# A change to a kernel

A Trainium2 kernel in raw Bass. Each change is traced through the code before it is run; then its result is given, and at the end why.

## The inputs

The reference program's inputs, by name, type and shape:

~~~text
x: float32 [16, 128, 256]
ctx_1024: float32 [16, 128, 256]
g_xattn: float32 [1]
g_ffn: float32 [1]
L0_xattn_wq: float32 [256, 256]
L0_xattn_bq: float32 [256]
L0_xattn_wk: float32 [256, 256]
L0_xattn_bk: float32 [256]
L0_xattn_wv: float32 [256, 256]
L0_xattn_bv: float32 [256]
L0_xattn_wo: float32 [256, 256]
L0_xattn_bo: float32 [256]
L0_ffn_ln_gamma: float32 [256]
L0_ffn_ln_beta: float32 [256]
L0_ffn_Wr: float32 [8, 256]
L0_ffn_W12: float32 [8, 2048, 256]
L0_ffn_W3: float32 [8, 256, 1024]
~~~

## The kernel

This version passes the check below. Parts that the changes do not touch are left out, as marked.

~~~python
from contextlib import ExitStack
import concourse.bass as bass
from concourse import mybir
F32 = mybir.dt.float32
F32R = mybir.dt.float32r
BF16 = mybir.dt.bfloat16
F16 = mybir.dt.float16
I32 = mybir.dt.int32
U32 = mybir.dt.uint32
ALU = mybir.AluOpType
ACT = mybir.ActivationFunctionType
AX_X = mybir.AxisListType.X
P = 128
SEQS, T, D = 16, 128, 256
H, HD = 16, 16
DC = D // P
SB = 2
XCUT = (0, 2, 6, 11, 16)
NSB = SEQS // SB
GH = 4
GPS = H // GH
NG = SB * GPS
E, K, FF = 8, 2, 1024
TOKENS = SEQS * T
CAP = -(-(-(-TOKENS * K * 5 // 4)) // E)
CT = CAP // P
ROW = D + E + 1
# ... lines 28 to 42 left out
LATE = 1.0e6
def gated_block(nc, x, ctxT, gates, biases, wqT, wkT, wvT, woT, bo, gamma, beta, wrT, w12T, w3T, out):
    with ExitStack() as top:
        def sem(name):
            return top.enter_context(nc.semaphore(name))
        def sb(stack, name, shape, dt):
            return stack.enter_context(nc.sbuf_tensor(name, shape, dt))
        buf = nc.dram_tensor("expert_rows", (E * CAP, ROW), F32).ap()
# ... lines 51 to 58 left out
        pa = ExitStack()
# ... lines 60 to 63 left out
        mv_all = sb(pa, "mv_all", [P, SEQS, 2], F32)
        rs_all = sb(pa, "rs_all", [P, SEQS], F32)
        ve_all = sb(pa, "ve_all", [P, SEQS], F32)
# ... lines 67 to 69 left out
        qS = [sb(pa, f"qS{i}", [P, HP, SB * T], F32R) for i in range(2)]
        q0 = qS[0][:, 0:2 * DC, :].rearrange("p (s c) t -> p s c t", s=2)
# ... lines 72 to 78 stand in the diff
        pT = [sb(pa, f"pT{i}", [P, 2, GH, T], F16) for i in range(2)]
        osum = sb(pa, "osum", [P, 8, HD], F32)
# ... lines 81 to 95 left out
        tg = sb(pa, "tg", [P, 2], F32)
        identb = sb(pa, "identb", [P, P], BF16)
# ... lines 98 to 106 stand in the diff
        mhalf = sb(pa, "mhalf", [P, SEQS], F32)
        xr = [sb(pa, f"xr{i}", [P, SB, ROW], F32) for i in range(2)]
        xnT = sb(pa, "xnT", [P, DC, SB * T], F32)
        st2 = sb(pa, "st2", [P, SB, 6], F32)
        mv2 = sb(pa, "mv2", [P, SB, 2], F32)
# ... lines 112 to 114 left out
        lgs = sb(pa, "lgs", [P, SB, E], F32)
        lex = sb(pa, "lex", [P, SB, E], F32)
# ... lines 117 to 131 stand in the diff
        many = sb(pa, "many", [P, E], F32)
        many_e = sb(pa, "many_e", [P, E], F32)
# ... lines 134 to 152 left out
        bank = [top.enter_context(nc.psum_tensor(f"bank{i}", [P, 512], F32)) for i in range(8)]
        S, Tb, O = bank[0:2], bank[2:4], bank[4:6]
        Xo, Xp = bank[6], bank[7]
# ... lines 156 to 158 left out
        ld_x = [sem(f"ld_x{i}") for i in range(len(XCUT) - 1)]
        ld_ctx = [sem(f"ld_ctx{i}") for i in range(2)]
        ld_wq, ld_wk, ld_wv, ld_wo, ld_wr = (sem(n) for n in ("ld_wq", "ld_wk", "ld_wv", "ld_wo", "ld_wr"))
        ld_b, ld_g, ld_c = sem("ld_b"), sem("ld_g"), sem("ld_c")
        ld_pad, st_x2 = sem("ld_pad"), sem("st_x2")
        ld_st = [sem(f"ld_st{i}") for i in range(2)]
        ld_rows = [sem(f"ld_rows{i}") for i in range(2)]
        ld_rows_rest = sem("ld_rows_rest")
        const_mem, pool_chain = sem("const_mem"), sem("pool_chain")
        pad_ok, ident_ok, const_ok, bias_ok = sem("pad_ok"), sem("ident_ok"), sem("const_ok"), sem("bias_ok")
        gates_ok, pool_ln1, pool_xbo = sem("gates_ok"), sem("pool_ln1"), sem("pool_xbo")
        dve_st, dve_mv1, dve_xn1 = sem("dve_st"), sem("dve_mv1"), sem("dve_xn1")
        pool_xc, pool_xn1 = sem("pool_xc"), sem("pool_xn1")
        pe_xT, act_xT, pe_q, act_qh, pe_k, act_kh = (sem(n) for n in ("pe_xT", "act_xT", "pe_q", "act_qh", "pe_k", "act_kh"))
# ... lines 173 to 179 stand in the diff
        dve_st2, dve_mv2, pool_rs2, pool_xg, pool_xr, dve_xg, dve_xr, pool_tok = (sem(n) for n in (
            "dve_st2", "dve_mv2", "pool_rs2", "pool_xg", "pool_xr", "dve_xg", "dve_xr", "pool_tok"))
        pe_x2T, act_x2T, pe_lg, dve_lg, dve_r, dve_c, act_ex = (sem(n) for n in ("pe_x2T", "act_x2T", "pe_lg", "dve_lg", "dve_r", "dve_c", "act_ex"))
        pool_sent = sem("pool_sent")
        dve_lgs, dve_mem, dve_wp, pe_rk, dve_rk, dve_idx = (sem(n) for n in ("dve_lgs", "dve_mem", "dve_wp", "pe_rk", "dve_rk", "dve_idx"))
        scattered = [sem(f"scattered{i}") for i in range(2)]
        pe_cnt, dve_cnt, flag_ok = sem("pe_cnt"), sem("dve_cnt"), sem("flag_ok")
        act_wh, dve_wl = sem("act_wh"), sem("dve_wl")
        pe_bT, act_bh, dve_bl = sem("pe_bT"), sem("act_bh"), sem("dve_bl")
        pe_gu, act_sil, dve_h, act_hh, dve_hl = (sem(n) for n in ("pe_gu", "act_sil", "dve_h", "act_hh", "dve_hl"))
        dve_passed, pool_passed = sem("dve_passed"), sem("pool_passed")
        pe_out, dve_ysc = sem("pe_out"), sem("dve_ysc")
# ... lines 192 to 200 stand in the diff
            return ((flags >> e) & 1) > 0
        def x_tile(i):
# ... lines 203 to 205 left out
        def _(sp):
# ... lines 207 to 233 left out
            def stack_keys(par, part, half):
                for h in range(2):
                    r = part * SR + h * HD
                    sp.dma_start(kS[par][r:r + HD, :, h, :].bitcast(F32).rearrange("d (c a) t -> d c a t", c=DC),
                                 kD[half].rearrange("(a h d) c t -> h d c a t", h=2, d=HD)[h]).then_inc(ld_k, 16)
# ... lines 239 to 241 left out
            def stack(n, par):
# ... lines 243 to 253 left out
                sp.wait_ge(dve_ql, n + 1)
                sp.dma_start(qD[1], q2[:, 1, :, :].bitcast(F32)).then_inc(sent_ql, 16)
                sp.wait_ge(sent_qh, 16 * n)
                stack_queries(par, 0, 0)
# ... lines 258 to 272 stand in the diff
                sp.wait_ge(dve_x2, SB * n + SB)
                sp.dma_start(out[0:TOKENS, :].rearrange("(i p) d -> p i d", p=P)[:, bass.ds(n * SB, SB), :],
                             x_all[:, bass.ds(n * SB * D, SB * D)].rearrange("p (i d) -> p i d", d=D)).then_inc(st_x2, 16)
# ... lines 276 to 290 stand in the diff
            load_stage(0, w12T[0, 0:P, :])
            load_stage(1, w12T[0, P:2 * P, :])
# ... lines 293 to 296 left out
            def load_rows(e, par):
                sp.dma_start(rows[par][:, :, :], buf[bass.ds(e * CAP, CAP), :].rearrange("(c p) w -> p c w", p=P))\
# ... lines 299 to 335 left out
        def _(pool):
# ... lines 337 to 341 left out
            pool.memset(ident32[:, :], 0.0).then_inc(const_mem, 1)
            pool.memset(identb[:, :], 0.0).then_inc(const_mem, 1)
            pool.memset(causal[:, :, :], 0.0).then_inc(const_mem, 1)
            pool.memset(before[:, :], 1.0).then_inc(const_mem, 1)
            pool.memset(padrow[:, :, :], 0.0).then_inc(const_mem, 1)
# ... lines 347 to 354 stand in the diff
            def rstd1(a, b):
                pool.wait_ge(dve_mv1, b)
                then(pool.tensor_scalar(ve_all[:, a:b], mv_all[:, a:b, 1], EPS, None, ALU.add))
                pool.tensor_tensor(rs_all[:, a:b], ve_all[:, a:b], mhalf[:, a:b], ALU.pow).then_inc(pool_ln1, 1)
            pool.affine_select(out=identb[:, :], in_=identb[:, :], compare_op=ALU.not_equal, fill=1.0, base=0,
                               pattern=[[-1, P]], channel_multiplier=1).then_inc(const_ok, 1)
            pool.affine_select(out=causal[:, :, :], in_=causal[:, :, :], compare_op=ALU.is_ge, fill=NEG, base=0,
                               pattern=[[0, GH], [-1, T]], channel_multiplier=1).then_inc(const_ok, 1)
            pool.affine_select(out=before[:, :], in_=before[:, :], compare_op=ALU.is_ge, fill=0.0, base=-1,
                               pattern=[[1, P]], channel_multiplier=-1).then_inc(const_ok, 1)
            rstd1(0, SB)
# ... lines 366 to 372 stand in the diff
            for e in range(E):
# ... lines 374 to 395 stand in the diff
                pool.tensor_tensor(xbo[par][:, :, :], x_all[:, bass.ds(n * SB * D, SB * D)].rearrange("p (i d) -> p i d", d=D),
                                   tbo[:, :].unsqueeze(1).to_broadcast([P, SB, D]), ALU.add).then_inc(pool_xbo, 1)
            def normalize_inputs(n):
                pool.wait_ge(pe_xT, n)
                seqs = bass.ds(n * SB, SB)
                pool.tensor_tensor(xn1[:, :, :], x_all[:, bass.ds(n * SB * D, SB * D)].rearrange("p (i d) -> p i d", d=D),
                                   mv_all[:, seqs, 0].unsqueeze(2).to_broadcast([P, SB, D]), ALU.subtract).then_inc(pool_xc, 1)
# ... lines 403 to 405 left out
            def norm2(m, j):
                i = SB * m + j
                pool.wait_ge(dve_mv2, i + 1).then_inc(pool_passed, 1)
                pool.tensor_scalar(lnv[:, j:j + 1], mv2[:, j, 1:2], 1.0 + EPS, EPS * EPS, ALU.mult, ALU.add).then_inc(pool_rs2, 1)
                pool.wait_ge(pool_rs2, 2 * i + 1)
                pool.tensor_tensor(lnr[:, j:j + 1], lnv[:, j:j + 1], mhalf[:, 0:1], ALU.pow).then_inc(pool_rs2, 1)
            def normalize2(m, mpar, j, reuse):
# ... lines 413 to 418 left out
                pool.wait_ge(pool_xg, 3 * i + 1)
                pool.tensor_tensor(r, r, lnr[:, j:j + 1].to_broadcast([P, D]), ALU.mult).then_inc(pool_xg, 1)
                pool.wait_ge(pool_xg, 3 * i + 2)
                pool.tensor_tensor(r, r, gab[:, :], ALU.mult).then_inc(pool_xg, 1)
                pool.wait_ge(pool_xg, 3 * i + 3)
                pool.tensor_tensor(r, r, beb[:, :], ALU.add).then_inc(pool_xr, 1)
            def token_numbers(m, mpar):
                if isinstance(m, int) and m == NSB - 1:
                    pool.wait_ge(dve_xr, SB).then_inc(pool_passed, 1)
                pool.tensor_copy(xr[mpar][:, :, D + E:ROW].bitcast(I32), tokid[:, bass.ds(m * SB, SB)].unsqueeze(2)).then_inc(pool_tok, 1)
            def dispatch(m, mpar):
                pool.wait_ge(pool_tok, m + 1).then_inc(pool_passed, 1)
                pool.wait_ge(dve_wp, m + 1).then_inc(pool_passed, 1)
                pool.wait_ge(dve_idx, m + 1).then_inc(pool_passed, 1)
                for r in range(K):
                    for j in range(SB):
                        c = r * SB + j
                        pool.indirect_dma_start(out=buf, out_offset=bass.IndirectOffsetOnAxis(slotu[mpar][:, c:c + 1], 0),
# ... lines 437 to 447 stand in the diff
                        normalize2(n - 1, 1 - par, 0, reuse)
                if prev1:
# ... lines 450 to 457 stand in the diff
            pool.wait_ge(dve_bo, 1)
            pool.wait_ge(gates_ok, 1)
# ... lines 460 to 473 stand in the diff
            body(NSB - 1, 1, True, True, True, False, False, NSB // 2 - 1)
# ... lines 475 to 484 left out
            def add_tile(e, par, c, done):
                pool.wait_ge(dve_ysc, CT * e + c + 1).then_inc(pool_passed, 1)
                pool.indirect_dma_start(out=out, out_offset=bass.IndirectOffsetOnAxis(rows[par][:, c, D + E:ROW].bitcast(U32), 0),
                                        in_=ysc[par][:, c, :], in_offset=None, bounds_check=TOKENS + CAP - 1,
                                        oob_is_err=True, compute_op=ALU.add).then_inc(done, 16)
# ... lines 490 to 507 left out
        def _(act):
# ... lines 509 to 516 left out
            def input_columns(n):
                act.wait_ge(pe_xT, n + 1)
                act.activation(xT[:, :, :], Xp[:, :].rearrange("p (c t) -> p c t", c=DC), ACT.Copy, scale=HD ** -0.5).then_inc(act_xT, 1)
            def queries(n, halves, bank):
                act.wait_ge(pe_q, n + 1)
                if not (isinstance(n, int) and n < 2):
                    act.wait_ge(sent_qh, 16 * (n - 1))
                for t in range(DC):
                    act.activation(halves[:, 0, t, :], bank[:, t * SB * T:(t + 1) * SB * T], ACT.Identity, bias=bq4[:, t:t + 1])\
                       .then_inc(act_qh, 1)
            def keys(n, bank):
                act.wait_ge(pe_k, n + 1)
                if isinstance(n, int) and n == 1:
                    for half in ld_km:
                        act.wait_ge(half, KM)
                elif not isinstance(n, int) or n > 1:
                    act.wait_ge(sent_kh, 16 * (n - 1))
                for t in range(DC):
                    act.activation(k2[:, 0, t, :], bank[:, t * SB * T:(t + 1) * SB * T], ACT.Identity, bias=bqkv[:, 1, t:t + 1])\
                       .then_inc(act_kh, 1)
# ... lines 537 to 548 stand in the diff
            def exps(G, g, early):
                act.wait_ge(dve_max, G + 1)
                if not early:
                    act.wait_ge(pe_t, G - 1)
                for h in range(GH):
                    ins = act.activation(p32[g % 2][:, h, :], S[g % 2][:, h * T:(h + 1) * T], ACT.Exp, bias=nm[g % 2][:, h:h + 1])
                ins.then_inc(act_exp, 1)
            def high_probs(G, g, early):
                act.wait_ge(pe_t, G + 1)
                if not early:
                    act.wait_ge(pe_pv, G - 1)
                act.activation(pT[g % 2][:, 0, :, :], Tb[g % 2][:, :].rearrange("p (h t) -> p h t", h=GH), ACT.Copy, scale=PSCALE).then_inc(act_hi, 1)
            def body(n, par, prev1, prev2, cur, nxt):
                for g in range(NG):
# ... lines 563 to 590 stand in the diff
            act.wait_ge(ident_ok, 1)
            act.activation(kM[:, 1, :, :].rearrange("p h (a t) -> p (h a) t", t=P),
                           ident32[:, :].unsqueeze(1).to_broadcast([P, 2 * H, P]), ACT.Copy, scale=0.0).then_inc(km_zero, 1)
# ... lines 594 to 606 stand in the diff
            body(NSB - 1, 1, True, True, True, False)
            for g in range(2):
                high_probs(NG * NSB - 2 + g, g, False)
                if g == 0:
                    output_columns(SEQS - 2, Xp)
            x2_columns(NSB - 2, Xo)
            output_columns(SEQS - 1, Xp)
# ... lines 614 to 692 left out
        def _(dve):
# ... lines 694 to 701 left out
            def normalize_inputs(n):
                if not (isinstance(n, int) and n == 0):
                    dve.wait_ge(pe_xT, n)
                for j in range(SB):
                    i = SB * n + j
                    dve.tensor_scalar(xn1[:, j, :], x_tile(i), mv_all[:, bass.ds(i, 1), 0], rs_all[:, bass.ds(i, 1)],
                                      ALU.subtract, ALU.mult).then_inc(dve_xn1, 1)
            def stats2(m, j):
                i = SB * m + j
                dve.wait_ge(dve_x2, i + 1)
                dve.bn_stats(st2[:, j, :], x_tile(i)).then_inc(dve_st2, 1)
                dve.wait_ge(dve_st2, i + 1).then_inc(dve_passed, 1)
                dve.bn_aggr(mv2[:, j, :], st2[:, j, :]).then_inc(dve_mv2, 1)
            def normalize2(j):
                m, mpar = NSB - 1, (NSB - 1) % 2
                i = SB * m + j
                dve.wait_ge(pool_rs2, 2 * i + 2)
                if j == 0:
                    dve.wait_ge(scattered[mpar], 16 * K * SB * (m // 2))
                r = xr[mpar][:, j, 0:D]
                dve.scalar_tensor_tensor(r, x_tile(i), mv2[:, j, 0:1], gab[:, :], ALU.subtract, ALU.mult).then_inc(dve_xg, 1)
                dve.wait_ge(dve_xg, j + 1)
                dve.scalar_tensor_tensor(r, r, lnr[:, j:j + 1], beb[:, :], ALU.mult, ALU.add).then_inc(dve_xr, 1)
# ... lines 725 to 737 left out
            def sum_exps(m):
                dve.wait_ge(act_ex, m + 1)
                dve.tensor_reduce(lsm[:, :], lex[:, :, :], AX_X, ALU.add).then_inc(dve_r, 1)
            def guard_sum(m):
                dve.wait_ge(dve_r, R_CHAIN * m + 1)
                dve.tensor_scalar(lse[:, :], lsm[:, :], 1e-12, None, ALU.add).then_inc(dve_r, 1)
# ... lines 744 to 752 stand in the diff
                    ins = dve.max_index(topi[:, j, :], top8[:, j, :], lgc[:, j, :])
                ins.then_inc(dve_c, 1)
            def pick_experts(m):
                dve.wait_ge(dve_c, C_CHAIN * m + 2)
                dve.tensor_tensor(pick[:, :, :, :], iota8[:, :].unsqueeze(1).unsqueeze(1).to_broadcast([P, K, SB, E]),
# ... lines 758 to 767 stand in the diff
                shift_logits(m)
            def all_probs(m, mpar):
# ... lines 770 to 776 stand in the diff
                pick_experts(m)
                members(m)
# ... lines 779 to 800 stand in the diff
                dve.wait_ge(pe_s, G + 1)
                dve.tensor_reduce(nm[g % 2][:, :], S[g % 2][:, :].rearrange("p (h t) -> p h t", t=T), AX_X, ALU.max, negate=True)\
                   .then_inc(dve_max, 1)
            def low_probs(G, g):
                dve.wait_ge(act_hi, G + 1)
                dve.scalar_tensor_tensor(pT[g % 2][:, 1, :, :], Tb[g % 2][:, :].rearrange("p (h t) -> p h t", h=GH), PSCALE,
                                         pT[g % 2][:, 0, :, :], ALU.mult, ALU.subtract).then_inc(dve_lo, 1)
            def heads_out(kk, k, early):
# ... lines 809 to 814 left out
                dve.reciprocal(orec[k % 2], ob[:, :, 3 * HD]).then_inc(dve_rec, 1)
# ... lines 816 to 847 left out
            def body(half, par, prev1, prev2, prev3, cur, nxt):
                n = 2 * half + par
                HPS = 2 * SB
                for g in range(NG):
                    G = NG * n + g
                    routed = n - 2 if prev2 else None
# ... lines 854 to 877 left out
                    if g < 2 and cur and not prev1:
                        stats1(*XCUT[2 + g:4 + g])
                    if g in (1, 3) and prev1:
# ... lines 881 to 883 left out
                    if g in (5, 7) and cur:
# ... lines 885 to 892 stand in the diff
                        members(routed)
                        gate_columns(routed, par)
                    if g in (2, 6) and prev1:
                        stats2(n - 1, g // 4)
                    if g == 7 and prev2:
                        slots(routed, par, Xo)
            def zero_keys(part, half):
                dve.tensor_scalar(kM[:, part, half * H // 2:(half + 1) * H // 2, :].rearrange("p h (a t) -> p (h a) t", t=P),
                                  ident32[:, :].unsqueeze(1).to_broadcast([P, H, P]), 0.0, None, ALU.mult).then_inc(km_zero, 1)
            def zero_stack(half):
                dve.tensor_scalar(kS[0][:, half * HP // 2:(half + 1) * HP // 2, :, :].rearrange("p h e (a t) -> p (h e a) t", t=P),
                                  ident32[:, :].unsqueeze(1).to_broadcast([P, H, P]), 0.0, None, ALU.mult).then_inc(ks_zero[0], 1)
# ... lines 905 to 920 left out
            dve.wait_ge(pe_bo, 1)
            dve.tensor_tensor(bob[:, :], bob[:, :], Tb[0][:, 0:D], ALU.add).then_inc(dve_bo, 1)
            dve.wait_ge(const_ok, CONSTS)
            dve.wait_ge(gates_ok, 1)
            body(0, 0, False, False, False, True, True)
# ... lines 926 to 932 stand in the diff
            body(NSB // 2 - 1, 1, True, True, True, True, False)
            halves = 2 * SEQS
            low_probs(NG * NSB - 2, 0)
            heads_out(halves - 2, 2, False)
            heads_scale(halves - 2, 2, SEQS - 2)
            low_probs(NG * NSB - 1, 1)
            gated(NSB - 1, 1, 0, Xp)
# ... lines 940 to 1059 left out
        def _(pe):
# ... lines 1061 to 1071 left out
            def queries(n, bank):
                pe.wait_ge(act_xT, n + 1)
                for t in range(DC):
                    for c in range(DC):
                        ins = nc.tensor.matmul(bank[:, t * SB * T:(t + 1) * SB * T], wq[:, c, t * P:(t + 1) * P], xT[:, c, :],
                                               start=(c == 0), stop=(c == DC - 1))
                ins.then_inc(pe_q, 1)
            def keys(n, par, bank, use):
                pe.wait_ge(ld_ctx[par], 16 * use)
                if bank is Xp:
                    pe.wait_ge(act_vf, n)
                for t in range(DC):
                    for c in range(DC):
                        ins = nc.tensor.matmul(bank[:, t * SB * T:(t + 1) * SB * T], wk[:, c, t * P:(t + 1) * P], cT[par][:, c, :],
                                               start=(c == 0), stop=(c == DC - 1))
                ins.then_inc(pe_k, 1)
            def values(n, par, bank):
                for b in range(SB):
                    for c in range(DC):
                        ins = nc.tensor.matmul(bank[:, b * D:(b + 1) * D], cT[par][:, c, b * T:(b + 1) * T], wv[:, c, :],
                                               start=(c == 0), stop=(c == DC - 1))
                ins.then_inc(pe_v, 1)
            def x2_columns(m, mpar, bank):
# ... lines 1095 to 1098 left out
                for c in range(DC):
                    for j in range(SB):
                        ins = nc.tensor.transpose(bank[:, (c * SB + j) * T:(c * SB + j + 1) * T], xr[mpar][:, j, c * P:(c + 1) * P], ident32[:, :])
                ins.then_inc(pe_x2T, 1)
            def logits(m, bank):
                pe.wait_ge(act_x2T, m + 1)
                for j in range(SB):
                    for c in range(DC):
                        ins = nc.tensor.matmul(bank[:, j * E:(j + 1) * E], xnT[:, c, j * T:(j + 1) * T], wr[:, c, :],
# ... lines 1108 to 1120 stand in the diff
                nc.tensor.matmul(S[g % 2][:, :], identb[:, :], causal[:, :, :], start=True, stop=False)
            def first_scores(g):
                b, hq = g // GPS, g % GPS
                if g == 0:
                    pe.wait_ge(dve_ql, 1)
# ... lines 1126 to 1154 left out
            def weigh_values(G, g, n, par, early):
                b, hq, k = g // GPS, g % GPS, g // 2
                if g == 0:
                    pe.wait_ge(pool_v3, n + 1)
                if g % 2 == 0 and not early:
                    pe.wait_ge(dve_on, 2 * SB * n + k - 1)
                pe.wait_ge(dve_lo, G + 1)
                for h in range(GH):
                    o = ((g % 2) * GH + h) * VW
                    for s in range(2):
                        ins = nc.tensor.matmul(O[k % 2][:, o:o + VW], pT[g % 2][:, s, h, :], V3[par][:, b, GH * hq + h, :],
                                               start=(s == 0), stop=(s == 1))
                ins.then_inc(pe_pv, 1)
            def output_columns(i, bank):
                pe.wait_ge(dve_on, 2 * i + 2)
                for c in range(DC):
                    ins = nc.tensor.transpose(bank[:, c * T:(c + 1) * T], oN[:, c * P:(c + 1) * P], ident32[:, :])
                ins.then_inc(pe_oT, 1)
            def project_out(i, bank):
                pe.wait_ge(act_oT, i + 1)
                for c in range(DC):
                    ins = nc.tensor.matmul(bank[:, 0:D], oT[:, c, :], wo[:, c, :], start=(c == 0), stop=(c == DC - 1))
                ins.then_inc(pe_y, 1)
            def body(n, par, prev1, prev2, prev3, cur, nxt, use):
                for g in range(NG):
                    G = NG * n + g
                    if cur and prev1:
# ... lines 1182 to 1205 stand in the diff
                        if prev2:
                            pe.wait_ge(dve_lg, n - 1)
                        else:
                            pe.wait_ge(dve_x2, SB * (n - 1) + 1)
# ... lines 1210 to 1229 stand in the diff
            pe.wait_ge(ident_ok, 1)
            pe.wait_ge(ld_wk, 16)
            keys(0, 0, K0, 1)
            input_columns(0, True, False)
            pe.wait_ge(ld_wv, 16)
            values(0, 0, Xo)
# ... lines 1236 to 1239 left out
            for c in range(DC):
                ins = nc.tensor.matmul(Tb[0][:, 0:D], bqkv[:, 2, c:c + 1].to_broadcast([P, P]), wo[:, c, :], start=(c == 0), stop=(c == DC - 1))
            ins.then_inc(pe_bo, 1)
            pe.wait_ge(const_ok, CONSTS)
            keep_running(Tb[1], 28)
            body(0, 0, False, False, False, True, True, 1)
            pe.wait_ge(ld_wr, 16)
# ... lines 1247 to 1253 stand in the diff
            body(NSB - 1, 1, True, True, True, True, False, None)
            first, second = SEQS - 2, SEQS - 1
            G = NG * NSB
            prob_columns(G - 2, 0, False)
            pe.wait_ge(act_vf, NSB)
            output_columns(first, Xp)
            weigh_values(G - 3, NG - 3, NSB - 1, 1, False)
# ... lines 1261 to 1267 stand in the diff
            pe.wait_ge(dve_x2, first + 1)
            output_columns(second, Xp)
            project_out(second, Xp)
            pe.wait_ge(dve_lg, NSB - 1)
            ranks(NSB - 2, Xo)
            keep_running(O[0], 22)
            pe.wait_ge(dve_x2, second + 1)
            x2_columns(NSB - 1, 1, Xp)
            logits(NSB - 1, Xp)
# ... lines 1277 to 1283 stand in the diff
                c, d = a // 2, a % 2
                o, w = CHUNKS[c]
                if isinstance(e, int) and e == 0 and a < 2:
# ... lines 1287 to 1297 left out
            for s in range(2):
                pe.wait_ge(scattered[s], 16 * K * SEQS // 2)
# ... lines 1300 to 1397 left out
~~~

## The check

Each version is built for the chip and then run in the instruction-level simulator with its race detector on. The run must end, and the outputs must be finite and agree with the reference within bounds. A version can fail by a data race, a semaphore race, a deadlock, NaN or inf, wrong values, a read of memory that it has not written, or a refusal by the build. The simulator fills memory that was never written with NaN and refuses most reads of bytes that still belong to an earlier tile.

## Change 1, to the kernel above

~~~diff
--- before.py
+++ after.py
@@ -72,7 +72,6 @@
         q2 = sb(pa, "q2", [P, 2, DC, SB * T], F32R)
         k2 = sb(pa, "k2", [P, 2, DC, SB * T], F32R)
         vf = sb(pa, "vf", [P, SB, D], F32)
-        vr = vf
         V3 = [sb(pa, f"V3_{i}", [P, SB, H, VW], BF16) for i in range(2)]
         nm = [sb(pa, f"nm{i}", [P, GH], F32) for i in range(2)]
         p32 = [sb(pa, f"p32_{i}", [P, GH, T], F32) for i in range(2)]
@@ -98,9 +97,10 @@
         causal = sb(pa, "causal", [P, GH, T], BF16)
         before = sb(pa, "before", [P, P], BF16)
         onesb = sb(pa, "onesb", [P, P], BF16)
-        iota_i = sb(pa, "iota_i", [P, 2, E], I32)
+        iota_i = sb(pa, "iota_i", [P, 3, E], I32)
         iota8 = sb(pa, "iota8", [P, E], F32)
-        ebase = sb(pa, "ebase", [P, E], F32)
+        ebase = sb(pa, "ebase", [P, E], BF16)
+        limit = sb(pa, "limit", [P, E], F32)
         tokid = sb(pa, "tokid", [P, SEQS], I32)
         padrow = sb(pa, "padrow", [P, CT, ROW], F32)
         zrow = sb(pa, "zrow", [P, D], F32)
@@ -117,15 +117,11 @@
         lsm = sb(pa, "lsm", [P, SB], F32)
         lse = sb(pa, "lse", [P, SB], F32)
         lrc = sb(pa, "lrc", [P, SB], F32)
-        prob = sb(pa, "prob", [P, SB, E], F32)
         top8 = sb(pa, "top8", [P, SB, 8], F32)
         topi = sb(pa, "topi", [P, SB, 8], U32)
         pick = sb(pa, "pick", [P, K, SB, E], F32)
-        member = sb(pa, "member", [P, SB, E], BF16)
-        seen = sb(pa, "seen", [P, E], BF16)
-        seen_add = sb(pa, "seen_add", [P, E], F32)
+        member = sb(pa, "member", [P, SEQS, E], BF16)
         late = sb(pa, "late", [P, SB, E], F32)
-        slot0 = sb(pa, "slot0", [P, SB, E], F32)
         slot = sb(pa, "slot", [P, SB, E], F32)
         pslot = sb(pa, "pslot", [P, K, SB, E], F32)
         two_e = sb(pa, "two_e", [P, E], F32)
@@ -173,7 +169,7 @@
         dve_kl, dve_ql = sem("dve_kl"), sem("dve_ql")
         km_zero, ks_zero, ld_km = sem("km_zero"), [sem("ks_zero0"), sem("ks_zero1")], [sem("ld_km0"), sem("ld_km1")]
         sent_qh, sent_ql, sent_kh, sent_kl, ld_q, ld_k = (sem(n) for n in ("sent_qh", "sent_ql", "sent_kh", "sent_kl", "ld_q", "ld_k"))
-        pe_v, pe_bo, dve_bo, act_vf, act_v1, pool_vr, act_v2, pool_v3 = (sem(n) for n in ("pe_v", "pe_bo", "dve_bo", "act_vf", "act_v1", "pool_vr", "act_v2", "pool_v3"))
+        pe_v, pe_bo, dve_bo, act_vf, pool_v, pool_v3 = (sem(n) for n in ("pe_v", "pe_bo", "dve_bo", "act_vf", "pool_v", "pool_v3"))
         pe_s, dve_max, act_exp = (sem(n) for n in ("pe_s", "dve_max", "act_exp"))
         pe_t, act_hi, dve_lo, pe_pv, dve_os, dve_rec, dve_on = (sem(n) for n in ("pe_t", "act_hi", "dve_lo", "pe_pv", "dve_os", "dve_rec", "dve_on"))
         pe_oT, act_oT, pe_y, dve_x2 = (sem(n) for n in ("pe_oT", "act_oT", "pe_y", "dve_x2"))
@@ -192,9 +188,9 @@
         added, added2, expert_added = sem("added"), sem("added2"), sem("expert_added")
         xrows = x.rearrange("(i p) d -> p i d", p=P)
         xv = x_all[:, :].rearrange("p (i d) -> p i d", d=D)
-        R_CHAIN = 4
+        R_CHAIN = 3
         C_CHAIN = 3
-        R_SLOT = 5
+        R_SLOT = 3
         PIECES = 12
         QW = UNIT // 4
         def more_rows(flags, e):
@@ -258,15 +254,8 @@
                 stack_queries(par, 1, 0)
                 sp.wait_ge(sent_ql, 16 * n)
                 stack_queries(par, 2, 1)
-            def pad(experts):
-                for e in experts:
-                    sp.dma_start(buf[e * CAP:(e + 1) * CAP, :].rearrange("(j p) w -> p j w", p=P),
-                                 padrow[:, :, :]).then_inc(ld_pad, 16)
             sp.wait_ge(km_zero, 3)
             spread_first_keys()
-            sp.wait_ge(pad_ok, 1)
-            sp.wait_ge(const_mem, 9)
-            pad(range(E // 2))
             sp.wait_ge(ks_zero[1], 1)
             stack(1, 1)
             def store_x2(n):
@@ -276,15 +265,12 @@
             def turn(n, par):
                 sp.wait_ge(pe_v, n - 1)
                 load_ctx(n, par)
-                if isinstance(n, int) and n == 2:
-                    pad(range(E // 2, E))
-                    sp.dma_start(out[TOKENS:TOKENS + CAP, :].rearrange("(j p) d -> p j d", p=P),
-                                 zrow[:, :].unsqueeze(1).to_broadcast([P, CT, D])).then_inc(ld_pad, 16)
+                if n == 2:
                     sp.wait_ge(ks_zero[0], 2)
                 stack(n, par)
                 store_x2(n - 2)
             turn(2, 0)
-            with sp.Fori(1, NSB // 2 - 1) as i:
+            for i in range(1, NSB // 2 - 1):
                 turn(2 * i + 1, 1)
                 turn(2 * i + 2, 0)
             turn(NSB - 1, 1)
@@ -347,8 +333,9 @@
             pool.memset(zrow[:, :], 0.0).then_inc(const_mem, 1)
             pool.memset(mhalf[:, :], -0.5).then_inc(const_mem, 1)
             pool.iota(iota_i[:, 0, :], pattern=[[1, E]], base=0, channel_multiplier=0).then_inc(const_mem, 1)
-            pool.iota(iota_i[:, 1, :], pattern=[[CAP, E]], base=0, channel_multiplier=0).then_inc(const_mem, 1)
-            pool.wait_ge(const_mem, 9)
+            pool.iota(iota_i[:, 1, :], pattern=[[CT, E]], base=0, channel_multiplier=0).then_inc(const_mem, 1)
+            pool.iota(iota_i[:, 2, :], pattern=[[CAP, E]], base=CAP, channel_multiplier=0).then_inc(const_mem, 1)
+            pool.wait_ge(const_mem, 10)
             pool.affine_select(out=ident32[:, :], in_=ident32[:, :], compare_op=ALU.not_equal, fill=1.0, base=0,
                                pattern=[[-1, P]], channel_multiplier=1).then_inc(ident_ok, 1)
             pool.iota(padrow[:, :, D + E].bitcast(I32), pattern=[[P, CT]], base=TOKENS, channel_multiplier=1).then_inc(pad_ok, 1)
@@ -366,7 +353,6 @@
             pool.wait_ge(ld_b, 16)
             pool.tensor_scalar(bq4[:, :], bqkv[:, 0, :], HD ** -0.5, None, ALU.mult).then_inc(bias_ok, 1)
             pool.memset(onesb[:, :], 1.0).then_inc(const_ok, 1)
-            pool.memset(seen[:, :], 0.0).then_inc(const_ok, 1)
             for v3 in V3:
                 pool.memset(v3[:, :, :, 3 * HD:3 * HD + 1], 1.0).then_inc(const_ok, 1)
                 pool.memset(v3[:, :, :, 3 * HD + 1:VW], 0.0).then_inc(const_ok, 1)
@@ -374,22 +360,34 @@
                 pool.memset(two_e[:, e:e + 1], float(2 ** e)).then_inc(const_ok, 1)
             pool.tensor_copy(iota8[:, :], iota_i[:, 0, :]).then_inc(const_ok, 1)
             pool.tensor_copy(ebase[:, :], iota_i[:, 1, :]).then_inc(const_ok, 1)
+            pool.tensor_copy(limit[:, :], iota_i[:, 2, :]).then_inc(const_ok, 1)
             for e in range(E):
                 if e > 0:
                     pool.memset(lower[:, e, 0:e], 1.0).then_inc(const_ok, 1)
                 pool.memset(lower[:, e, e:E], 0.0).then_inc(const_ok, 1)
             then(pool.iota(tokid[:, :], pattern=[[P, SEQS]], base=0, channel_multiplier=1))
+            vh = "p b (h d) -> p b h d"
+            def values_parts(n, par):
+                v = vf[:, :, :].rearrange(vh, d=HD)
+                pool.wait_ge(act_vf, n + 1)
+                pool.tensor_copy(V3[par][:, :, :, 0:HD], v).then_inc(pool_v, 1)
+                pool.wait_ge(pool_v, 3 * n + 1)
+                pool.tensor_tensor(v, v, V3[par][:, :, :, 0:HD], ALU.subtract).then_inc(pool_v, 1)
+                pool.wait_ge(pool_v, 3 * n + 2)
+                pool.tensor_copy(V3[par][:, :, :, HD:2 * HD], v).then_inc(pool_v, 1)
+                pool.wait_ge(pool_v, 3 * n + 3)
+                pool.tensor_tensor(V3[par][:, :, :, 2 * HD:3 * HD], v, V3[par][:, :, :, HD:2 * HD], ALU.subtract).then_inc(pool_v3, 1)
+            def pad(experts):
+                for e in experts:
+                    pool.dma_start(buf[e * CAP:(e + 1) * CAP, :].rearrange("(j p) w -> p j w", p=P), padrow[:, :, :]).then_inc(ld_pad, 16)
+            def zero_spare_rows():
+                pool.dma_start(out[TOKENS:TOKENS + CAP, :].rearrange("(j p) d -> p j d", p=P),
+                               zrow[:, :].unsqueeze(1).to_broadcast([P, CT, D])).then_inc(ld_pad, 16)
             rstd1(*XCUT[1:3])
+            values_parts(0, 0)
             pool.memset(kS[1][:, :, :, :].bitcast(F32), 0.0).then_inc(ks_zero[1], 1)
-            vh = "p b (h d) -> p b h d"
-            def values_rest(n, par):
-                pool.wait_ge(act_v1, n + 1)
-                pool.tensor_tensor(vr[:, :, :].rearrange(vh, d=HD), vf[:, :, :].rearrange(vh, d=HD), V3[par][:, :, :, 0:HD], ALU.subtract)\
-                    .then_inc(pool_vr, 1)
-            def values_third(n, par):
-                pool.wait_ge(act_v2, n + 1)
-                pool.tensor_tensor(V3[par][:, :, :, 2 * HD:3 * HD], vr[:, :, :].rearrange(vh, d=HD), V3[par][:, :, :, HD:2 * HD], ALU.subtract)\
-                    .then_inc(pool_v3, 1)
+            pool.wait_ge(pad_ok, 1)
+            pad((0, 1))
             def residual(n, par, prev1):
                 if prev1:
                     pool.wait_ge(dve_x2, SB * n - SB)
@@ -437,11 +435,16 @@
                                                 in_=xr[mpar][:, j, :], in_offset=None, bounds_check=E * CAP - 1,
                                                 oob_is_err=False).then_inc(scattered[mpar], 16)
             def body(n, par, prev1, prev2, cur, nxt, nxt2, reuse):
-                if cur:
-                    values_third(n, par)
-                    residual(n, par, prev1)
+                if cur and prev1:
+                    values_parts(n, par)
                 if nxt2:
                     normalize_inputs(n + 2)
+                if cur:
+                    residual(n, par, prev1)
+                if n < 2:
+                    pad((3 * n + 2, 3 * n + 3, 3 * n + 4))
+                if n == 1:
+                    zero_spare_rows()
                 if prev1:
                     norm2(n - 1, 0)
                     if cur:
@@ -450,8 +453,6 @@
                     norm2(n - 1, 1)
                     if cur:
                         normalize2(n - 1, 1 - par, 1, reuse)
-                if nxt:
-                    values_rest(n + 1, 1 - par)
                 if prev2 and cur:
                     token_numbers(n - 2, par)
                     dispatch(n - 2, par)
@@ -460,14 +461,13 @@
             then(pool.tensor_scalar(tbo[:, :], bob[:, :], tg[:, 0:1], None, ALU.mult))
             for s in range(len(XCUT) - 1):
                 pool.wait_ge(ld_x[s], 16)
-            values_rest(0, 0)
             body(0, 0, False, False, True, True, True, None)
             rstd1(XCUT[2], SEQS)
             body(1, 1, True, False, True, True, True, None)
             pool.wait_ge(ld_pad, 16 * (E + 1))
             body(2, 0, True, True, True, True, True, None)
             body(3, 1, True, True, True, True, True, 1)
-            with pool.Fori(2, NSB // 2 - 1) as i:
+            for i in range(2, NSB // 2 - 1):
                 body(2 * i, 0, True, True, True, True, True, i - 1)
                 body(2 * i + 1, 1, True, True, True, True, True, i)
             body(NSB - 2, 0, True, True, True, True, False, NSB // 2 - 2)
@@ -537,12 +537,6 @@
             def values(n, bank):
                 act.wait_ge(pe_v, n + 1)
                 act.activation(vf[:, :, :], bank[:, :].rearrange("p (b d) -> p b d", d=D), ACT.Copy).then_inc(act_vf, 1)
-            def values1(n, par):
-                act.wait_ge(act_vf, n + 1)
-                act.activation(V3[par][:, :, :, 0:HD], vf[:, :, :].rearrange("p b (h d) -> p b h d", d=HD), ACT.Copy).then_inc(act_v1, 1)
-            def values2(n, par):
-                act.wait_ge(pool_vr, n + 1)
-                act.activation(V3[par][:, :, :, HD:2 * HD], vr[:, :, :].rearrange("p b (h d) -> p b h d", d=HD), ACT.Copy).then_inc(act_v2, 1)
             def output_columns(i, bank):
                 act.wait_ge(pe_oT, i + 1)
                 act.activation(oT[:, :, :], bank[:, 0:D].rearrange("p (c t) -> p c t", c=DC), ACT.Copy).then_inc(act_oT, 1)
@@ -563,28 +557,24 @@
                     G = NG * n + g
                     if (cur and g >= 2) or (prev1 and g < 2):
                         high_probs(G - 2, g % 2, not prev1 and g < 4)
+                    if cur:
+                        exps(G, g, not prev1 and g < 2)
                     if g == 7 and nxt:
                         values(n + 1, Xp)
-                    if cur:
-                        exps(G, g, not prev1 and g < 2)
+                    if g == 0 and prev1:
+                        output_columns(SB * (n - 1), Xo)
                     if g == 0 and nxt:
                         keys(n + 1, Xp)
-                    if g == 0 and prev1:
-                        output_columns(SB * (n - 1), Xo)
                     if g == 2 and prev2:
                         x2_columns(n - 2, Xo)
-                    if g == 7 and nxt:
-                        values1(n + 1, 1 - par)
+                    if g == 4 and prev1:
+                        output_columns(SB * (n - 1) + 1, Xo)
                     if g == 4 and prev2:
                         exps_of_logits(n - 2)
-                    if g == 4 and prev1:
-                        output_columns(SB * (n - 1) + 1, Xo)
                     if g == 2 and nxt:
                         queries(n + 1, q2, Xp)
                     if g == 1 and nxt:
                         input_columns(n + 1)
-                    if g == 1 and prev1 and cur:
-                        values2(n, par)
             act.wait_ge(ld_g, 16)
             act.activation(tg[:, :], gate[:, :], ACT.Tanh).then_inc(gates_ok, 1)
             act.wait_ge(ld_b, 16)
@@ -594,13 +584,11 @@
             keys(0, K0)
             input_columns(0)
             values(0, Xo)
-            values1(0, 0)
             act.wait_ge(bias_ok, 1)
             queries(0, q0, Q0)
-            values2(0, 0)
             body(0, 0, False, False, True, True)
             body(1, 1, True, False, True, True)
-            with act.Fori(1, NSB // 2 - 1) as i:
+            for i in range(1, NSB // 2 - 1):
                 body(2 * i, 0, True, True, True, True)
                 body(2 * i + 1, 1, True, True, True, True)
             body(NSB - 2, 0, True, True, True, True)
@@ -744,9 +732,6 @@
             def invert_sum(m):
                 dve.wait_ge(dve_r, R_CHAIN * m + 2)
                 dve.reciprocal(lrc[:, :], lse[:, :]).then_inc(dve_r, 1)
-            def expert_probs(m):
-                dve.wait_ge(dve_r, R_CHAIN * m + 3)
-                dve.tensor_tensor(prob[:, :, :], lex[:, :, :], lrc[:, :].unsqueeze(2).to_broadcast([P, SB, E]), ALU.mult).then_inc(dve_r, 1)
             def sort_experts(m):
                 dve.wait_ge(dve_c, C_CHAIN * m + 1).then_inc(dve_passed, 1)
                 for j in range(SB):
@@ -758,10 +743,11 @@
                                   topi[:, :, 0:K].rearrange("p j r -> p r j").unsqueeze(3).to_broadcast([P, K, SB, E]), ALU.is_equal).then_inc(dve_c, 1)
             def members(m):
                 dve.wait_ge(dve_c, C_CHAIN * m + 3)
-                dve.tensor_tensor(member[:, :, :], pick[:, 0, :, :], pick[:, 1, :, :], ALU.add).then_inc(dve_mem, 1)
+                dve.tensor_tensor(member[:, SB * m:SB * (m + 1), :], pick[:, 0, :, :], pick[:, 1, :, :], ALU.add).then_inc(dve_mem, 1)
             def gate_columns(m, mpar):
-                dve.wait_ge(dve_r, R_CHAIN * m + 4)
-                dve.tensor_scalar(xr[mpar][:, :, D:D + E], prob[:, :, :], tg[:, 1:2], None, ALU.mult).then_inc(dve_wp, 1)
+                dve.wait_ge(dve_r, R_CHAIN * m + 3)
+                dve.scalar_tensor_tensor(xr[mpar][:, :, D:D + E], lex[:, :, :], tg[:, 1:2], lrc[:, :].unsqueeze(2).to_broadcast([P, SB, E]),
+                                         ALU.mult, ALU.mult).then_inc(dve_wp, 1)
             def shifted_logits(m, bank):
                 clip_logits(m, bank)
                 sort_logits(m)
@@ -770,7 +756,6 @@
                 sum_exps(m)
                 guard_sum(m)
                 invert_sum(m)
-                expert_probs(m)
                 gate_columns(m, mpar)
             def choose_experts(m):
                 sort_experts(m)
@@ -779,22 +764,17 @@
             def slots(m, mpar, bank, probs_between=False):
                 dve.wait_ge(pe_rk, m + 1)
                 rk = bank[:, 0:SB * E].rearrange("p (j e) -> p j e", e=E)
-                dve.tensor_scalar(late[:, :, :], rk, float(CAP), LATE, ALU.is_ge, ALU.mult).then_inc(dve_rk, 1)
-                dve.tensor_tensor(slot0[:, :, :], rk, ebase[:, :].unsqueeze(1).to_broadcast([P, SB, E]), ALU.add).then_inc(dve_rk, 1)
-                dve.tensor_reduce(seen_add[:, :], member[:, :, :].rearrange("p j e -> p e j"), AX_X, ALU.add).then_inc(dve_rk, 1)
+                dve.tensor_tensor(late[:, :, :], rk, limit[:, :].unsqueeze(1).to_broadcast([P, SB, E]), ALU.is_ge).then_inc(dve_rk, 1)
                 if probs_between:
                     invert_sum(m)
-                dve.wait_ge(dve_rk, R_SLOT * m + 3)
-                dve.tensor_tensor(slot[:, :, :], slot0[:, :, :], late[:, :, :], ALU.add).then_inc(dve_rk, 1)
-                dve.tensor_tensor(seen[:, :], seen[:, :], seen_add[:, :], ALU.add)
-                if probs_between:
-                    expert_probs(m)
-                dve.wait_ge(dve_rk, R_SLOT * m + 4)
+                dve.wait_ge(dve_rk, R_SLOT * m + 1)
+                dve.scalar_tensor_tensor(slot[:, :, :], late[:, :, :], LATE, rk, ALU.mult, ALU.add).then_inc(dve_rk, 1)
+                dve.wait_ge(dve_rk, R_SLOT * m + 2)
                 dve.tensor_tensor(pslot[:, :, :, :], pick[:, :, :, :], slot[:, :, :].unsqueeze(1).to_broadcast([P, K, SB, E]), ALU.mult)\
                    .then_inc(dve_rk, 1)
                 if probs_between:
                     gate_columns(m, mpar)
-                dve.wait_ge(dve_rk, R_SLOT * m + 5)
+                dve.wait_ge(dve_rk, R_SLOT * m + 3)
                 with nc.allow_low_precision(reason="whole numbers, one of the eight summands is not zero"):
                     dve.tensor_reduce(slotu[mpar][:, :].rearrange("p (r j) -> p r j", j=SB), pslot[:, :, :, :], AX_X, ALU.add).then_inc(dve_idx, 1)
             def largest(G, g):
@@ -885,8 +865,6 @@
                         k = (g - 5) // 2
                         heads_out(HPS * n + k, k, not prev1 and k == 0)
                         heads_scale(HPS * n + k, k, SB * n - 1 if prev1 else None)
-                    if g == 5 and prev2:
-                        expert_probs(routed)
                     if (cur and g >= 2) or (prev1 and g < 2):
                         low_probs(G - 2, g % 2)
                     if g == 6 and prev2:
@@ -926,7 +904,7 @@
             body(0, 1, True, False, False, True, True)
             body(1, 0, True, True, False, True, True)
             body(1, 1, True, True, True, True, True)
-            with dve.Fori(2, NSB // 2 - 1) as i:
+            for i in range(2, NSB // 2 - 1):
                 body(i, 0, True, True, True, True, True)
                 body(i, 1, True, True, True, True, True)
             body(NSB // 2 - 1, 0, True, True, True, True, True)
@@ -1108,13 +1086,15 @@
                                                start=(c == 0), stop=(c == DC - 1))
                 ins.then_inc(pe_lg, 1)
             def ranks(m, bank):
+                first = SB * m
+                rk = bank[:, 0:SB * E].rearrange("p (j e) -> p j e", e=E)
+                nc.tensor.matmul(rk, onesb[:, :], ebase[:, :].unsqueeze(1).to_broadcast([P, SB, E]), start=True, stop=False)
+                for j in range(first):
+                    nc.tensor.matmul(rk, onesb[:, :], member[:, j, :].unsqueeze(1).to_broadcast([P, SB, E]), start=False, stop=False)
                 pe.wait_ge(dve_mem, m + 1)
-                rk = bank[:, 0:SB * E].rearrange("p (j e) -> p j e", e=E)
-                nc.tensor.matmul(rk, before[:, :], member[:, :, :], start=True, stop=False)
                 for j in range(1, SB):
-                    nc.tensor.matmul(rk[:, j:SB, :], onesb[:, :], member[:, 0:SB - j, :], start=False, stop=False)
-                nc.tensor.matmul(rk, onesb[:, :], seen[:, :].unsqueeze(1).to_broadcast([P, SB, E]), start=False, stop=True)\
-                    .then_inc(pe_rk, 1)
+                    nc.tensor.matmul(rk[:, j:SB, :], onesb[:, :], member[:, first:first + SB - j, :], start=False, stop=False)
+                nc.tensor.matmul(rk, before[:, :], member[:, first:first + SB, :], start=False, stop=True).then_inc(pe_rk, 1)
             def mask(G, g, early):
                 if not early:
                     pe.wait_ge(act_exp, G - 1)
@@ -1182,24 +1162,25 @@
                         scores(G, g, n, par)
                     elif cur:
                         first_scores(g)
-                    if g == 7 and prev2:
-                        pe.wait_ge(dve_x2, SB * n)
-                        ranks(n - 2, Xo)
                     if (cur and g >= 2) or (prev1 and g < 2):
                         prob_columns(G - 2, g % 2, not prev1 and g < 4)
-                    if g == 2 and prev2:
+                    if cur and g >= 3:
+                        weigh_values(G - 3, g - 3, n, par, not prev1 and g < 7)
+                    elif prev1 and g < 3:
+                        weigh_values(G - 3, NG + g - 3, n - 1, 1 - par, False)
+                    if g == 0 and prev1:
+                        if prev3:
+                            pe.wait_ge(dve_rk, R_SLOT * (n - 3) + 2)
+                        elif prev2:
+                            pe.wait_ge(dve_x2, SB * (n - 1))
+                        else:
+                            pe.wait_ge(act_vf, 1)
+                        output_columns(SB * (n - 1), Xo)
+                    elif g == 1 and prev1:
+                        project_out(SB * (n - 1), Xo)
+                    elif g == 2 and prev2:
                         pe.wait_ge(dve_x2, SB * (n - 1) + 1)
                         x2_columns(n - 2, par, Xo)
-                    if nxt:
-                        if g == 0:
-                            keys(n + 1, 1 - par, Xp, use)
-                        elif g == 2:
-                            queries(n + 1, Xp)
-                        elif g == 6:
-                            pe.wait_ge(dve_ql, n + 2)
-                            values(n + 1, 1 - par, Xp)
-                    if g == 1 and prev1:
-                        project_out(SB * (n - 1), Xo)
                     elif g == 3 and prev2:
                         logits(n - 2, Xo)
                     elif g == 4 and prev1:
@@ -1210,20 +1191,18 @@
                         output_columns(SB * (n - 1) + 1, Xo)
                     elif g == 5 and prev1:
                         project_out(SB * (n - 1) + 1, Xo)
-                    if g == 1 and nxt:
+                    elif g == 7 and prev2:
+                        pe.wait_ge(dve_x2, SB * n)
+                        ranks(n - 2, Xo)
+                    if g == 0 and nxt:
+                        keys(n + 1, 1 - par, Xp, use)
+                    elif g == 1 and nxt:
                         input_columns(n + 1, False, not prev1)
-                    if cur and g >= 3:
-                        weigh_values(G - 3, g - 3, n, par, not prev1 and g < 7)
-                    elif prev1 and g < 3:
-                        weigh_values(G - 3, NG + g - 3, n - 1, 1 - par, False)
-                    if g == 0 and prev1:
-                        if prev3:
-                            pe.wait_ge(dve_rk, 5 * (n - 3) + 2)
-                        elif prev2:
-                            pe.wait_ge(dve_x2, SB * (n - 1))
-                        else:
-                            pe.wait_ge(act_vf, 1)
-                        output_columns(SB * (n - 1), Xo)
+                    elif g == 2 and nxt:
+                        queries(n + 1, Xp)
+                    elif g == 6 and nxt:
+                        pe.wait_ge(dve_ql, n + 2)
+                        values(n + 1, 1 - par, Xp)
             def keep_running(bank, n):
                 for _ in range(n):
                     nc.tensor.transpose(bank[:, 0:P], ident32[:, :], ident32[:, :])
@@ -1247,7 +1226,7 @@
             body(1, 1, True, False, False, True, True, 2)
             body(2, 0, True, True, False, True, True, 2)
             body(3, 1, True, True, True, True, True, 3)
-            with pe.Fori(2, NSB // 2 - 1) as i:
+            for i in range(2, NSB // 2 - 1):
                 body(2 * i, 0, True, True, True, True, True, i + 1)
                 body(2 * i + 1, 1, True, True, True, True, True, i + 2)
             body(NSB - 2, 0, True, True, True, True, True, NSB // 2)
@@ -1261,7 +1240,7 @@
             prob_columns(G - 1, 1, False)
             project_out(first, Xp)
             weigh_values(G - 2, NG - 2, NSB - 1, 1, False)
-            pe.wait_ge(dve_rk, 5 * (NSB - 3) + 2)
+            pe.wait_ge(dve_rk, R_SLOT * (NSB - 3) + 2)
             x2_columns(NSB - 2, 0, Xo)
             weigh_values(G - 1, NG - 1, NSB - 1, 1, False)
             logits(NSB - 2, Xo)
@@ -1277,7 +1256,9 @@
             pe.wait_ge(dve_lg, NSB)
             ranks(NSB - 1, Xp)
             pe.wait_ge(dve_idx, NSB)
-            nc.tensor.matmul(Xo[:, 0:E], onesb[:, :], seen[:, :], start=True, stop=True).then_inc(pe_cnt, 1)
+            for j in range(SEQS):
+                ins = nc.tensor.matmul(Xo[:, 0:E], onesb[:, :], member[:, j, :], start=(j == 0), stop=(j == SEQS - 1))
+            ins.then_inc(pe_cnt, 1)
             def rows_columns(e, par, use, a):
                 if a == 0:
                     pe.wait_ge(ld_rows[par], 16 * use)
~~~

### Trace

1. The hunks in order.
 - `vr = vf` is dropped.
 - `iota_i` gets 3 rows, `ebase` becomes BF16, `limit` is new.
 - `prob`, `seen`, `seen_add` and `slot0` go, and `member` becomes [P, SEQS, E].
 - Semaphores `act_v1`, `pool_vr`, `act_v2` give way to `pool_v`.
 - `R_CHAIN` goes 4→3 and `R_SLOT` 5→3.
 - SP loses the padding DMAs and its waits on `pad_ok` and `const_mem`.
 - Five `Fori` loops become Python loops.
 - Pool gains an iota, `limit`, `values_parts`, `pad`, `zero_spare_rows` and a new body order.
 - ACT loses `values1` and `values2`, and some calls swap.
 - DVE gets a fused `gate_columns` and a shorter `slots`.
 - PE gets a new `ranks`, a new body order, and a count over all of `member`.

2. Constants. `const_mem` counts 7 memsets (ident32, identb, causal, before, padrow, zrow, mhalf) plus 3 iotas, which is 10, and Pool waits for 10. On `const_ok`, the `seen` memset goes (-1) and the `limit` copy comes (+1), so `CONSTS` (defined in left-out lines) still fits. `limit` and `ebase` are first read by DVE and PE after `wait_ge(const_ok, CONSTS)`.

3. Slot arithmetic. 2048 tokens × K=2 × 5/4 = 5120, so CAP=640 and CT=5. `ebase[e]` = 5e ≤ 35, exact in bf16. `onesb` sums it over 128 partitions to 640e = e·CAP. `limit[e]` = 640 + 640e, so `rk >= limit` is equivalent to rank ≥ CAP. `slot = late*LATE + rk` equals the old rank + base + late term. Each DVE operation that reads `rk` takes one PSUM tensor (`rk`) and one SBUF tensor, within the PSUM rule of the Trainium skill.

4. `ranks`, m=0: ebase with `start=True`, no earlier tiles, wait `dve_mem` 1, tile 0 into column block 1, then `before` on tiles 0 and 1 with stop. For m=3, tiles 0..5 are read before `wait_ge(dve_mem, 4)`. Are they written? `ranks(2)` on the same queue waited for `dve_mem` 3, covering tiles 0..5. For m=7, tiles 0..13 are covered by the wait for 7 in `ranks(6)`. The first matmul clears the bank's bits and sets all 16 columns, so the partial column block adds correctly.

5. The first matmul now writes the bank before the `dve_mem` wait. Is the bank free? In the body `pe.wait_ge(dve_x2, SB * n)` precedes it, so the last projection in `Xo` has been consumed. In the tail, `dve_lg` NSB-1 and NSB precede `ranks(NSB-2, Xo)` and `ranks(NSB-1, Xp)`. That closes it.

6. Reuse of `Xo` after `slots`: `rk` is read by the first and second `dve_rk` operations. PE waits `R_SLOT * (n - 3) + 2`; for n=5 that is 8, the `slot` operation of m=2 (counts 7, 8, 9). Both reads are finished. The tail wait 3·5+2=17 is the `slot` of m=5. The old literal 5 is gone from both places. The final count in `Xo` follows `dve_idx` NSB; it sums 16 tiles and gives the same total as `seen`.

7. The DVE chains. `dve_r` gets sum, guard, invert: 3 per m, with waits +1, +2, +3. `dve_rk` gets late, slot, pslot: waits +1, +2, +3. With `probs_between`, `invert_sum` precedes `gate_columns`, which waits +3. `gate_columns` reads `lex`, `tg` and `lrc` from SBUF. `lrc` is a zero-stride third operand of the right shape.

8. `lex` is now read later, by `gate_columns(m)`. Can ACT overwrite it for m+1 first? ACT can form those exponentials only from DVE's logits of m+1, produced by a later DVE instruction; its printed chain runs `clip_logits`, `sort_logits`, `shift_logits` (ACT's own wait is left out). The Trainium skill says VectorE is strict FIFO and a next operation starts only when the pipe is empty unless not held, warning that this does not make a dependent read safe. This is a read followed by a later write elsewhere. Several DVE waits on other chains also lie between. For `lrc`, the next `invert_sum` on DVE waits for `dve_r` 3(m+1)+2, far downstream. No overlap can be built from the printed lines.

9. `values_parts`. For n=0, `pool_v` goes 1, 2, 3 against waits 1, 2, 3; for n=4, waits 13, 14, 15; for n=7, 22, 23, 24. Each Pool read of what Pool wrote, and the in-place write of `v`, has its own wait. The operands are all SBUF, so legal for Pool.

10. Who may overwrite `vf` while Pool reads it? ACT `values(n+1)` waits `pe_v` n+2. PE issues `values(n+1)` at g=6, after `weigh_values` g=0 of n (issued at g=3), which waited `pool_v3` n+1. So the last Pool read is done. For n=0 the same holds with `pool_v3` 1.

11. Who may still read `V3[par]` when Pool rewrites it for n? PE's last reads for n-2 are at g=2 of body n-1. Pool waits `act_vf` n+1, which follows `pe_v` n+1, issued at g=6 of body n-1. The Trainium skill states that matmuls complete in program order. Closed.

12. Pool prologue: `values_parts(0, 0)` now blocks before the `kS[1]` memset. Could ACT `values(0)` need something later on Pool? It needs PE `values(0, 0, Xo)`, which needs `ident_ok`, weights and first inputs; the Pool work among these (`ident_ok`, `rstd1(0, SB)`) is earlier. `ks_zero[1]` is needed only by `stack(1, 1)`. No cycle appears.

13. Pool body: `values_parts(n)` needs ACT g=7 of body n-1; `normalize_inputs(n+2)` needs `pe_xT` n+2, made at PE g=1 of body n; then comes `residual(n)`. PE does not need `pool_v3` n+1 before g=3, nor `residual(n)` before body n+1. Dispatch of n-2 waits for slots at DVE g=7 of body n, which need no V3 of n+1. It runs free.

14. PE order. At g=0, `output_columns` now precedes keys. It needs slots of n-3, from DVE body n-1 g=7, which do not need the new keys. At g=1 `weigh_values` g=6 of n-1 waits `dve_on` 4(n-1)+2, available at DVE g=7 of body n-1. At g=3 the wait is 4n-1, from DVE g=1; at g=5 it is 4n, from g=3; at g=7 it is 4n+1, from g=5. The `elif` arms have distinct g, so none hides another. ACT's swaps match: columns before keys at g=0, `output_columns` before `exps_of_logits` at g=4, and `values` after `exps` at g=7. None of these waits on the call now behind it. `Xp` still has `act_vf` and `dve_ql` guards on keys and values.

15. Padding. Counts on `ld_pad`: 2 in the prologue, 3 at n=0 (experts 2, 3, 4), 3 at n=1 (5, 6, 7), 1 for spare rows: 9 = E+1. All nine precede `wait_ge(ld_pad, 16 * (E + 1))`, which asks for the full total, so partial increments cannot satisfy it. The source `padrow` is covered by `const_mem` 10 and `pad_ok`, `zrow` by `const_mem`. Scatters start in body 2, after that wait. The Trainium skill warns of descriptor overflow in the Pool carveout; each pad has 640 runs, and no printed limit is crossed.

16. Unrolling. NSB=8, so `range(2, 3)` gives n=4, 5, and SP's `range(1, 3)` gives turns 3 to 6, between 2 and 7. `reuse` is 1 and 2 as before. The tests `isinstance(n, int)` in ACT keys and queries treat n>1 alike either way; `stack` and parts of `normalize2` are left out. `SB * m` in `members` is now a plain integer in every call.

17. Space grows by about 0.1 KiB (`member` +224 B, less the dropped small tiles). The total cannot be formed.

18. Weighing: no count, order or value disagrees. The riskiest new access is Pool's in-place splitting of `vf` beside ACT's next `values`, closed by `pe.wait_ge(pool_v3, n + 1)` ahead of PE `values`. The next is the late read of `lex`, which rests on DVE order. The forecast is that the version passes, with residual doubt in left-out lines.

Verdict before the run: it passes the check (chance of passing: 84 in 100).

### Result

The version failed with a data race.

~~~text
RaceCondition: Single-core race (core 0)
WRITE(mv2) without proper synchronization with prior op READ(mv2) which is Pool instruction #85, but this WRITE is only synchronized with Pool instructions through #80.
Prior Instruction I-486 :  PL TensorScalarPtr out=[dt.float32@lnv_set:[[2, 128], [1, 1]]] in=[dt.float32@mv2_set+1:[[4, 128], [1, 1]], 1.00001, 0.00000000010000000000000002] op0=AluOpType.mult reverse0=False op1=AluOpType.add reverse1=False apply_transpose=False is_tensor_scalar_addr=False is_scalar_tensor_tensor=False is_tensor_tensor_scan=False negate_second_output=False  update:S[pool_rs2]++1
Current Instruction I-2927 : DVE BNStatsAggregate out=[dt.float32@mv2_set:[[4, 128], [1, 2]]] in=[dt.float32@st2_set:[[12, 128], [1, 6]]]  update:S[dve_mv2]++1
~~~

## Trying a fix

The message pairs Pool #85, the `norm2` `tensor_scalar` reading `mv2[:, 0, 1:2]`, with I-2927, the `bn_aggr` of a later `stats2(m, 0)`. DVE is ordered only through Pool #80. If Pool DMAs count, #80 fits `residual(1)`, with four DMAs before `norm2(0, 0)`.

`stats2(m, j)` waits for `dve_x2` and `dve_st2`, neither of which counts Pool's read. Before, `values_rest(n + 1)` stood in Pool body n after `norm2`; ACT's `values2` waited for its `pool_vr` at g=1, and DVE's `low_probs` at g=2 waited for ACT's later `act_hi`. Removing `values_rest` and `values2` cut that path; `pool_v3` reaches PE only at g=3.

The repair must order `bn_aggr` after the previous readers. `pool_xg` at 3·(i−SB)+1 follows `norm2` and the first step of `normalize2`, which likely reads the mean. Placed inside `stats2`, it serves both j.

~~~diff
--- before.py
+++ after.py
@@ -699,4 +699,6 @@
                 dve.wait_ge(dve_x2, i + 1)
                 dve.bn_stats(st2[:, j, :], x_tile(i)).then_inc(dve_st2, 1)
+                if m > 0:
+                    dve.wait_ge(pool_xg, 3 * (i - SB) + 1)
                 dve.wait_ge(dve_st2, i + 1).then_inc(dve_passed, 1)
                 dve.bn_aggr(mv2[:, j, :], st2[:, j, :]).then_inc(dve_mv2, 1)
~~~

For m=1, j=0 the wait is 1, for m=7, j=1 it is 37; Pool normalizes pairs 0 to 6, reaching 42. Each later increment follows Pool's own wait on the earlier count, so no semaphore race appears. The awaited work lies in Pool's previous body and needs nothing from the waiting DVE step, so no cycle forms. No space is added. Doubt remains about a second ordering that the deleted ACT and Pool handshake supplied in left-out lines. Chance of passing: 77 in 100.

The patched version passed the check.

The run confirms that the added wait orders `bn_aggr` after Pool's reads; the patched version was not run on a chip. It cures the fault and keeps the change. One number given before the run was wrong: for m=7, j=1 the wait is 3·(15−2)+1 = 40, and 37 belongs to m=7, j=0; both lie below the 42 that Pool reaches. It gives up DVE running ahead of Pool at g=2; at g=6 the read is already ordered through `heads_out`, so there the wait adds nothing for `norm2`. That the first `pool_xg` step reads the mean is a guess at left-out lines.

## Why change 1 failed

The deciding rule comes from the message: a write must be synchronised with a prior read. `mv2` has one copy, and no direct wait ever protected its rewrite; at g=2 only the handshake for the second part of `V3` did, through ACT's queue order. The Trainium skill's architecture page calls engines independent and unsynchronised access a real hazard, so a lagging Pool on chip could read the wrong variance (not run).

The trace in hindsight. No step visited `mv2`. Step 1 listed `act_v1`, `pool_vr` and `act_v2` as removed, but nothing asked which other accesses those waits had ordered. Steps 9 to 11 tested only `vf` and `V3`. Step 14 tested the moved calls for deadlock and named the guards of `Xp`, but did not test `mv2`. Step 13 even wrote "PE does not need `pool_v3` n+1 before g=3", which is the gap: `stats2` runs at g=2.

The printed code showed it: `if g in (2, 6) and prev1:` calls `stats2(n - 1, g // 4)`, with only `dve_x2` and `dve_st2` waits inside, and the diff deletes `values2(n, par)` at g=1. The g=6 call is covered, because `heads_out` at g=5 takes results of a `weigh_values` that followed `pool_v3` n+1.

Step 18's "no count, order or value disagrees" is therefore false as to order. The counts in steps 2, 5, 6, 7, 9 and 15 and the 0.1 KiB of step 17 recount correctly.

To carry over. When a change deletes a cross-engine handshake, list every reused buffer that the same chain ordered through the queues on both sides, here `mv2`, and check at which loop position the wait that remains first takes effect.
